# A change to a kernel

A Trainium2 kernel in raw Bass. Each change is traced through the code before it is run; then its result is given, and at the end why.

## The inputs

From the reference program:

~~~python
kernel_name = 'mk_conv_preact_d1_conv_nchw64_r2_933e22'
~~~

The reference program's inputs, by name, type and shape:

~~~text
x: float32 [4, 32, 128, 128]
L0_conv_qw: float32 [32, 32, 3, 3]
L0_conv_qb: float32 [32]
L0_conv_kw: float32 [32, 32, 3, 3]
L0_conv_kb: float32 [32]
L0_conv_vw: float32 [32, 32, 3, 3]
L0_conv_vb: float32 [32]
L0_conv_gq: float32 [128]
L0_conv_bq: float32 [128]
L0_conv_gk: float32 [128]
L0_conv_bk: float32 [128]
L0_conv_gv: float32 [128]
L0_conv_bv: float32 [128]
L0_conv_bias_table: float32 [225, 8]
L0_conv_proj_w: float32 [128, 128]
L0_conv_proj_b: float32 [128]
L0_conv_c1w: float32 [32, 32, 3, 3]
L0_conv_c1b: float32 [32]
L0_conv_c2w: float32 [32, 32, 3, 3]
L0_conv_c2b: float32 [32]
~~~

## The kernel

This version passes the check below. Parts that the changes do not touch are left out, as marked.

~~~python
from contextlib import ExitStack
import numpy as np
import concourse.bass as bass
from concourse import mybir
F32 = mybir.dt.float32
F16 = mybir.dt.float16
BF16 = mybir.dt.bfloat16
ALU = mybir.AluOpType
ACT = mybir.ActivationFunctionType
AX = mybir.AxisListType
RMAX = bass.bass_isa.ReduceOp.max
P = 128
B, C, IMG = 4, 32, 128
WIN = 16
TS = WIN // 2
TOK = TS * TS
E = 4 * C
HEADS = 8
HD = E // HEADS
HP = HEADS // 2
NROW = IMG // WIN
NWIN = IMG // WIN
PAIRS = NROW * NWIN // 2
G = IMG // 2
NT = G * G
HROWS = WIN + 2
HWIN = HROWS * TS
QKV = 3 * E
VW = 2 * HD + 1
GN_EPS = 1e-5
LN_EPS = 1e-5
SCALE = (C // HEADS) ** -0.5
# ... lines 33 to 40 stand in the diff
T2R = 8
T2N = G // T2R
def conv_attention(nc, x_al, x_sh, mask, wqkv, bqkv, bias_t, proj_t, vecs, w1, w2, ident, sel_mean, sel_ones, tok_ident, out):
    with ExitStack() as ctx:
        def sb(name, shape, dt=F32):
            return ctx.enter_context(nc.sbuf_tensor(name, shape, dt))
        def psum(name, shape, dt=F32):
            return ctx.enter_context(nc.psum_tensor(name, shape, dt))
        def sem(name):
            return ctx.enter_context(nc.semaphore(name))
# ... lines 51 to 55 left out
        ox_ps = psum("ox_ps", [P, 512])
        vec = sb("vec", [P, NVEC])
        idf = sb("idf", [P, P])
        selm = sb("selm", [P, P])
        tokid = sb("tokid", [P, TOK])
        maskt = sb("maskt", [P, HWIN])
        ones_f = sb("ones_f", [P, P])
        ones_b = sb("ones_b", [P, P], BF16)
        wst = sb("wst", [P, 4, QKV])
        w_hi = sb("w_hi", [P, 4, QKV], F16)
        w_lo = sb("w_lo", [P, 4, QKV], F16)
        bst = sb("bst", [P, QKV])
        b_parts = sb("b_parts", [P, QKV], BF16)
        b_tmp = sb("b_tmp", [P, QKV], BF16)
        biasS = sb("biasS", [P, 2, HP * TOK])
        projw = sb("projw", [P, P])
# ... lines 72 to 79 stand in the diff
        cqk = sb("cqk", [P, 4])
        qk_aff = sb("qk_aff", [P, 4])
        s_inv = sb("s_inv", [P, 1])
        neg_half = sb("neg_half", [P, 4])
        pbias = sb("pbias", [P, 1])
        wait_slot = sb("wait_slot", [P, 1])
        xst = sb("xst", [P, NT])
        gst = sb("gst", [P, 8, 6])
# ... lines 88 to 95 stand in the diff
        xnf = [sb(f"xnf{i}", [P, NWIN, HWIN]) for i in range(2)]
        x_hi = [sb(f"x_hi{i}", [P, 4, NWIN * TOK], F16) for i in range(2)]
        x_lo = [sb(f"x_lo{i}", [P, 4, NWIN * TOK], F16) for i in range(2)]
        ot = [sb(f"ot{i}", [P, 512]) for i in range(2)]
# ... lines 100 to 106 left out
        v_bd = [sb(f"v_bd{i}", [P, HP, 2, VW]) for i in range(8)]
# ... lines 108 to 111 left out
        on = [sb(f"on{i}", [P, 2, 2, HP, HD]) for i in range(2)]
        qk_t = [sb(f"qk_t{i}", [P, 2, 2 * P]) for i in range(2)]
        q_hi = [sb(f"q_hi{i}", [P, 4, 2, TOK], F16) for i in range(2)]
# ... lines 115 to 121 stand in the diff
        setup_pe = sem("setup_pe")
        weights_ready = sem("weights_ready")
        loaded_xst = sem("loaded_xst")
        loaded_xs = [sem(f"loaded_xs{i}") for i in range(2)]
        gn_chain = sem("gn_chain")
# ... lines 127 to 130 left out
        xr_begun = sem("xr_begun")
# ... lines 132 to 156 left out
        ot_copied = sem("ot_copied")
        proj_done = sem("proj_done")
        xr_added = sem("xr_added")
        c1_done = sem("c1_done")
        gelu_done = sem("gelu_done")
        h_border = sem("h_border")
        c2_done = sem("c2_done")
        xf_loaded = [sem(f"xf_loaded{i}") for i in range(2)]
        res_added = sem("res_added")
        ln_pow = sem("ln_pow")
        h_rows = sem("h_rows")
        h_raw = sem("h_raw")
        scores_bank = sem("scores_bank")
        y_ready = sem("y_ready")
# ... lines 171 to 177 left out
        def steps(e, b, step):
# ... lines 179 to 184 left out
            for i in EPILOGUE:
                step(i, b * PAIRS, b * (PAIRS // 2), b * NROW, b * (NROW // 2), 0)
        def at_offset(t, a):
            return t[:, a, :].rearrange("p (w i j) -> p w i j", w=NWIN, i=TS)
        def rows_under(t, a):
            g = t[:, :, :].rearrange("p w (i z j) -> p w i z j", z=2, j=TS)
            return g[:, :, a // 2:a // 2 + TS, a % 2, :]
        def by_head(y):
            return y.rearrange("p (y h x) -> p h y x", y=2, h=HEADS)
# ... lines 194 to 199 stand in the diff
        def images(e, image):
            with e.Fori(0, B - 1) as b:
                image(b, True)
            image(B - 1, False)
        def has(n):
            return 0 <= n < PAIRS
# ... lines 206 to 216 stand in the diff
                else:
                    sp.wait_ge(xn_done, b * NROW + 1)
                sp.dma_start(xs[r % 2][:, :, :], x_sh[b, :, r, :].rearrange("p (w t) -> p w t", w=NWIN)).then_inc(
                    loaded_xs[r % 2], 16)
            def image(b, followed):
                for r in range(2, NROW):
                    row(b, r)
                if followed:
                    sp.wait_ge(xr_begun, b + 2)
                    sp.dma_start(xst[:, :], x_al[b + 1]).then_inc(loaded_xst, 16)
                    row(b + 1, 0)
                    row(b + 1, 1)
                for t in range(T2N):
                    if t >= 2:
                        sp.wait_ge(y_ready, b * T2N + (t - 1) + 1)
                    else:
                        sp.wait_ge(y_ready, b * T2N + 1)
                    sp.dma_start(xf[t % 2][:, :], x_al[b, :, 512 * t:512 * (t + 1)]).then_inc(xf_loaded[t % 2], 16)
                    if t >= 1:
                        sp.wait_ge(y_ready, b * T2N + t + 1)
                        sp.dma_start(out[b, :, 512 * (t - 1):512 * t], yt[(t - 1) % 2][:, :]).then_inc(
                            stored[(t - 1) % 2], 16)
# ... lines 239 to 244 stand in the diff
            for i in range(2):
                sp.wait_ge(stored[i], 16 * B * T2N // 2 + 16)
        @block.vector
        def _(v):
            n = [0]
            def link(ins):
                n[0] += 1
                ins.then_inc(setup_dve, 1)
                v.wait_ge(setup_dve, n[0])
            v.memset(neg_half[:, :], -0.5).then_inc(xr_begun, 1)
            v.memset(wait_slot[:, :], 0.0).then_inc(xn_done, 1)
            v.memset(s_inv[:, :], 0.0).then_inc(res_added, RES0)
# ... lines 257 to 311 stand in the diff
                ins = v.bn_stats(gst[:, j, :], xst[:, 512 * j:512 * (j + 1)])
# ... lines 313 to 338 stand in the diff
                    v.wait_ge(xlo_done, (r0 + (r - 1)) * 4)
                v.scalar_tensor_tensor(
# ... lines 341 to 357 stand in the diff
                    if i % 4 == 0 and 2 <= (i + 8) // 4 < NROW:
                        row((i + 8) // 4, r0, rr0)
                    if i % 2 == 1 and has(i + 1):
# ... lines 361 to 374 left out
                        v.tensor_tensor(k_lo[h % 2][:, :], qk_t[h % 2][:, 1, :], k_hi[h % 2][:, :],
                                        ALU.subtract).then_inc(qk_split, 1)
                    if has(i + 4):
# ... lines 378 to 381 left out
                        for t in range(3):
                            ins = v.bn_stats(ln_st[m % 2][:, t, :], y_ps[m % 2][:, E * t:E * (t + 1)])
                        ins.then_inc(ln_stats, 1)
                        v.wait_ge(ln_stats, p0 + (m + 1))
                        v.tensor_copy(wait_slot[:, :], vec[:, 0:1])
                        for t in range(3):
                            ins = v.bn_aggr(ln_mv[m % 2][:, t, :], ln_st[m % 2][:, t, :])
                        ins.then_inc(ln_moments, 1)
# ... lines 390 to 396 stand in the diff
                        v.wait_ge(scores_done, p0 + (i + 1))
                        if i >= 4:
                            v.wait_ge(ptr_done, p0 + (i - 3))
                        v.scalar_tensor_tensor(sc[i % 4][:, :, :, :].rearrange("p (a h) w k -> p a (h w k)", a=2),
                                               s_ps[:, :, 0:256], s_inv[:, 0:1], biasS[:, :, :],
                                               ALU.mult, ALU.add).then_inc(biased, 1)
# ... lines 403 to 405 left out
                        v.tensor_reduce(mx[i % 2][:, :, :], sc[i % 4][:, :, :, :], AX.X, ALU.max).then_inc(maxed, 1)
                    if has(i - 2):
                        m = i - 2
                        v.wait_ge(pv_done, p0 + (m + 1))
                        v.reciprocal(rs[m % 2][:, :, :], o_ps[:, :, :, VW - 1]).then_inc(sums_inv, 1)
# ... lines 411 to 413 left out
                        for par in range(2):
                            q = slice(64 * par, 64 * par + 64)
                            ins = v.tensor_tensor(
                                on[m % 2][q, :, par, :, :],
                                o_ps[q, :, :, HD * par:HD * (par + 1)].rearrange("p h w d -> p w h d"),
                                rs[m % 2][q, :, :].rearrange("p h w -> p w h").unsqueeze(3).to_broadcast(
                                    [64, 2, HP, HD]),
# ... lines 421 to 430 stand in the diff
                border(b, BORDER1, 1)
                if followed:
# ... lines 433 to 449 stand in the diff
            scales(0)
            row(0, 0, 0, first=True)
            row(1, 0, 0, first=True)
# ... lines 453 to 461 stand in the diff
                for r in range(2):
                    for a in range(4):
                        part(r, a, b * PAIRS, b * NROW, first)
            def part(r, a, p0, r0, first=False):
                pool.wait_ge(xhi_done, (r0 + r) * 4 + a + 1)
                if r >= 2 or not first:
# ... lines 468 to 473 stand in the diff
                        m = i + 4
                        j = m % 2
                        pool.wait_ge(ln_moments, p0 + (m + 1))
                        if m >= 2:
                            pool.wait_ge(ln_v, p0 + (m - 1))
                        pool.tensor_tensor(ln_ve[j][:, :], ln_mv[j][:, :, 1], eps_y[:, :], ALU.add)
                        pool.tensor_scalar(ln_nm[j][:, :], ln_mv[j][:, :, 0], -1.0, None, ALU.mult).then_inc(
# ... lines 481 to 485 left out
                        pool.tensor_tensor(ln_nr[j][:, :], ln_nm[j][:, :], ln_rs[j][:, :], ALU.mult).then_inc(
                            ln_scales, 1)
                    if has(i):
                        pool.wait_ge(maxed, p0 + (i + 1))
                        pool.tensor_tensor(sc[i % 4][:, :, :, :], sc[i % 4][:, :, :, :],
                                           mx[i % 2][:, :, :].unsqueeze(3).to_broadcast([P, HP, 2, TOK]),
                                           ALU.subtract).then_inc(shifted, 1)
# ... lines 493 to 506 stand in the diff
                        part(r, a, b * PAIRS, b * NROW, first)
            def part(r, a, p0, r0, first=False):
                act.wait_ge(xn_done, r0 + (r + 1) + 1)
                if r >= 2 or not first:
# ... lines 511 to 521 stand in the diff
                        for a in parts_of[i % 4]:
                            part((i + 8) // 4, a, p0, r0)
                    if i % 2 == 0 and has(i + 2):
# ... lines 525 to 528 left out
                        for t in range(2):
                            ins = act.activation(qk_t[h % 2][:, t, :], t_ps[:, t, :, :].rearrange("p a n -> p (a n)"),
                                                 ACT.Identity, scale=qk_aff[:, 2 * t:2 * t + 1],
                                                 bias=qk_aff[:, 2 * t + 1:2 * t + 2])
                        ins.then_inc(qkt_done, 1)
                    if has(i - 1):
# ... lines 535 to 538 left out
                        act.activation(pt[m % 2][:, :, :], pt_ps[:, :, :], ACT.Copy).then_inc(pt_copied, 1)
                    if i % 4 == 2 and i >= 6:
                        r = (i - 6) // 4
                        act.wait_ge(ot_done, p0 + (4 * r + 4))
                        if r >= 2:
                            act.wait_ge(proj_done, r0 + (r - 1))
                        act.activation(ot[r % 2][:, :], ox_ps[:, :], ACT.Copy).then_inc(ot_copied, 1)
                    if has(i + 4):
# ... lines 547 to 551 left out
                        for t in range(2):
                            ins = act.activation(qk_n[j][:, t, :].rearrange("p (h y x) -> p h y x", h=HEADS, y=2),
                                                 by_head(y_ps[j][:, E * t:E * (t + 1)]), ACT.Identity,
                                                 scale=ln_rs[j][:, t:t + 1], bias=ln_nr[j][:, t:t + 1])
                        ins.then_inc(ln_qk, 1)
                        if m >= 8:
                            act.wait_ge(pv_done, p0 + (m - 7))
                        for w in range(2):
                            q = slice(64 * w, 64 * w + 64)
                            ins = act.activation(
                                v_bd[m % 8][q, :, w, 0:2 * HD].rearrange("p h (a y x) -> p h a y x", a=2, y=2),
                                y_ps[j][q, 2 * E:3 * E].rearrange("p (y h a x) -> p h a y x", y=2, h=HP, a=2),
                                ACT.Identity,
                                scale=ln_rs[j][q, 2:3], bias=ln_nr[j][q, 2:3])
                        ins.then_inc(ln_v, 1)
                    if has(i):
                        act.wait_ge(shifted, p0 + (i + 1))
                        act.activation(sc[i % 4][:, :, :, :], sc[i % 4][:, :, :, :], ACT.Exp).then_inc(exped, 1)
# ... lines 570 to 602 stand in the diff
                    pe.wait_ge(h_raw, b * RAW1 + (t - 1))
                elif t in (10, 11):
                    pe.wait_ge(biased, b * PAIRS + PAIRS)
                elif t == 12:
                    pe.wait_ge(gelu_done, b * T1N + 9)
                else:
# ... lines 609 to 625 stand in the diff
                        if s == 0:
                            pe.wait_ge(xlo_done, (r0 + (r + 1)) * 4)
                        if m >= 2:
                            pe.wait_ge(ln_v, p0 + (m - 1))
                        elif m == 0:
                            pe.wait_ge(res_added, b * T2N - 2 + RES0)
                        y = y_ps[m % 2][:, 0:QKV]
                        pe.matmul(y, ones_b[0:96, :], b_parts[0:96, :], start=True, stop=False)
                        for a in range(4):
                            cols = {0: slice(0, E // 2), 3: slice(E // 2, E)}.get(a, slice(0, E))
                            for xx, ww in ((x_hi, w_hi), (x_hi, w_lo), (x_lo, w_hi)):
                                ins = pe.matmul(y.rearrange("p (t e) -> p t e", t=3)[:, :, cols],
                                                xx[r % 2][:, a, P * s:P * (s + 1)],
                                                ww[:, a, :].rearrange("p (t e) -> p t e", t=3)[:, :, cols],
                                                start=False, stop=(a == 3 and xx is x_lo))
                        ins.then_inc(conv_done, 1)
                    for t in c1_in.get(i, ()):
                        c1(b, t)
                    if has(i + 3):
                        m = i + 3
                        pe.wait_ge(ln_qk, p0 + (m + 1))
                        if m % 2 == 0 and m >= 2:
                            pe.wait_ge(qkt_done, h0 + m // 2)
# ... lines 649 to 654 stand in the diff
                        if i == 0:
                            pe.wait_ge(res_added, b * T2N + RES0)
                        if i >= 1:
                            pe.wait_ge(biased, p0 + i)
                        for hp in range(HP):
                            rows = slice(32 * hp, 32 * hp + 32)
                            if hp >= 2:
                                pe.wait_ge(scores_bank, (p0 + i) * 2 + (hp - 1))
                            for w in range(2):
                                tok = slice(P * (i % 2) + TOK * w, P * (i % 2) + TOK * (w + 1))
                                c0 = (hp // 2) * 128 + TOK * w
                                for n, (qq, kk) in enumerate(((q_hi, k_hi), (q_hi, k_lo), (q_lo, k_hi))):
                                    ins = pe.matmul(s_ps[:, hp % 2, c0:c0 + TOK], qq[h % 2][rows, 2 * (i % 2) + w, :, :].rearrange("p a t -> p (a t)"),
                                                    kk[h % 2][rows, tok], start=(n == 0), stop=(n == 2))
                            if hp < 2:
                                ins.then_inc(scores_bank, 1)
                        ins.then_inc(scores_done, 1)
                    if has(i - 1):
# ... lines 673 to 679 left out
                        ins.then_inc(ptr_done, 1)
                    if has(i - 2):
# ... lines 682 to 689 left out
                        ins.then_inc(pv_done, 1)
                    if has(i - 3):
                        m = i - 3
                        pe.wait_ge(normed, p0 + (m + 1))
                        if m % 4 == 0 and m >= 4:
                            pe.wait_ge(xr_added, r0 + m // 4)
# ... lines 696 to 699 left out
                        ins.then_inc(ot_done, 1)
# ... lines 701 to 707 left out
                for t in range(T2N):
                    if t == 0:
                        pe.wait_ge(h_border, b * 2 + 1)
                    if T2R * (t + 1) + 1 > T1R * BORDER1:
                        pe.wait_ge(h_border, b * 2 + 2)
                    if 1 <= t < 4:
                        pe.wait_ge(gelu_done, b * T1N + (10 + t))
                    elif t >= 4:
# ... lines 716 to 724 stand in the diff
            images(pe, image)
def _phases(n):
    p = np.arange(P)
    return p // (2 * C), p // C % 2, p % C
def _group_weights(w, e_out, shift):
    py, px, ci = _phases(P)
    oy, ox, co = e_out
    wp = np.zeros((P, 4, len(co)), w.dtype)
# ... lines 733 to 761 left out
def _lay_out(inputs):
# ... lines 763 to 771 left out
    mask = np.repeat(np.stack([inside[:, c:c + 2 * TS:2] for c in range(4)]), C, axis=0).reshape(P, HWIN)
    e = np.arange(E)
    order = [hp for bank in range(2) for hp in range(bank, HP, 2)]
    hd, py, c4, px = np.unravel_index(e, (HEADS, 2, HD // 4, 2))
    f_nat = (hd * (HD // 4) + c4) * 4 + py * 2 + px
    py, hd, c4, px = np.unravel_index(e, (2, HEADS, HD // 4, 2))
# ... lines 778 to 780 left out
    r_v = np.concatenate([f_nat[HD * (2 * hp + par):HD * (2 * hp + par + 1)] for par in range(2) for hp in order])
    e_ph = _phases(P)
    e_m = e_ph[2] * 4 + e_ph[0] * 2 + e_ph[1]
    wqkv = np.concatenate([_row_weights(g["qw"], e_qk), _row_weights(g["kw"], e_qk), _row_weights(g["vw"], e_v)],
                          axis=2)
    bqkv = np.concatenate([g["qb"][e_qk[2]], g["kb"][e_qk[2]], g["vb"][e_v[2]]])
    bqkv = np.ascontiguousarray(np.broadcast_to(bqkv, (P, QKV)))
    w1 = _group_weights(g["c1w"], e_ph, (1, 1, -1))
    w2 = _group_weights(g["c2w"], e_ph, (-1, -1, 1))
    pos = np.stack(np.meshgrid(np.arange(TS), np.arange(TS), indexing="ij")).reshape(2, -1)
    rel = pos[:, :, None] - pos[:, None, :] + TS - 1
    full = g["bias_table"][rel[0] * (2 * TS - 1) + rel[1]]
    bias_t = np.stack([full[:, :, [2 * hp + par for hp in order]] for par in range(2)])
    bias_t = np.broadcast_to(bias_t.transpose(0, 1, 3, 2)[:, :, :, None, :], (2, TOK, HP, 2, TOK))
# ... lines 795 to 802 stand in the diff
    sel_ones[[0, 32, 64]] = 1.0
    tok_ident = np.tile(np.eye(TOK, dtype=np.float32), (2, 1))
    arrays = dict(x_al=x_al, x_sh=x_sh, mask=mask, wqkv=wqkv, bqkv=bqkv, bias_t=bias_t, proj_t=proj_t, vecs=vecs,
                  w1=w1, w2=w2, ident=ident, sel_mean=sel_mean, sel_ones=sel_ones, tok_ident=tok_ident)
    return {k: np.ascontiguousarray(v) for k, v in arrays.items()}, None
~~~

## The check

Each version is built for the chip and then run in the instruction-level simulator with its race detector on. The run must end, and the outputs must be finite and agree with the reference within bounds. A version can fail by a data race, a semaphore race, a deadlock, NaN or inf, wrong values, a read of memory that it has not written, or a refusal by the build. The simulator fills memory that was never written with NaN and refuses most reads of bytes that still belong to an earlier tile. The race detector takes semaphore waits and drains, with what follows from them, as order. Queue order serves between TensorE's matmuls and transposes, except in the row-tile case below; on another engine it does not order a compute instruction's write after an earlier compute instruction's read, whatever the distance. It also counts as data races, when nothing orders them, two engines on one PSUM bank and 32-partition quadrant, reads included; two matmuls from different row tiles of one tiling mode into one bank and quadrant; and two Pool instructions in which different Q7 cores both read or both write the same 16 partitions, the cores being counted from each operand's start partition. A wait on an engine's compute instruction covers its earlier compute instructions. Most reads of SBUF or PSUM bytes last written under another tensor's name are refused, padding included.

## Change 1, to the kernel above

~~~diff
--- before.py
+++ after.py
@@ -33,8 +33,10 @@
 XN_UP = 64.0
 W_TOP = 16.0
 QK_TOP = 8192.0
+F16_TOP = 60000.0
 LN_BOUND = float(E) ** 0.5
-GQ, BQ, GK, BK, EVEN, ODD, GV, BV, PB, C1B, C2B = range(11)
+GN_BOUND = float(IMG)
+GQ, BQ, GK, BK, GV, BV, PB, C1B, EVEN, ODD, C2B = range(11)
 NVEC = 11
 T1R = 5
 T1N = (G + 1) // T1R
@@ -72,8 +74,22 @@
         projg = sb("projg", [P, P])
         w1s = sb("w1s", [P, 4, P])
         w2s = sb("w2s", [P, 4, P])
-        amax = sb("amax", [P, 8])
-        amax_all = sb("amax_all", [P, 8])
+        w1_hi = sb("w1_hi", [P, 4, P], F16)
+        w1_lo = sb("w1_lo", [P, 4, P], F16)
+        w2_hi = sb("w2_hi", [P, 4, P], F16)
+        w2_lo = sb("w2_lo", [P, 4, P], F16)
+        A_VEC, A_PROJ, A_C1, A_C2 = 3, 11, 12, 13
+        amax = sb("amax", [P, 14])
+        amax_all = sb("amax_all", [P, 14])
+        vb = sb("vb", [P, 2])
+        bound = sb("bound", [P, 2])
+        up = sb("up", [P, 2])
+        wtop = sb("wtop", [P, 2])
+        w_up = sb("w_up", [P, 2])
+        y_up = sb("y_up", [P, 2])
+        y_down = sb("y_down", [P, 2])
+        c2_scale = sb("c2_scale", [P, 1])
+        x_down = sb("x_down", [P, 1])
         cw = sb("cw", [P, 3])
         sw = sb("sw", [P, 3])
         eps_y = sb("eps_y", [P, 3])
@@ -88,8 +104,12 @@
         gmv = sb("gmv", [P, 2])
         gm = sb("gm", [P, 8])
         maskr = sb("maskr", [P, HWIN])
-        xr = sb("xr", [P, G + 2, G + 2])
-        hgrid = sb("hgrid", [P, G + 1, G + 1])
+        xr = sb("xr", [P, G, G])
+        xr_hi = sb("xr_hi", [P, G + 2, G + 2], F16)
+        xr_lo = sb("xr_lo", [P, G + 2, G + 2], F16)
+        hst = [sb(f"hst{i}", [P, T1R, G + 1]) for i in range(6)]
+        h_hi = sb("h_hi", [P, G + 1, G + 1], F16)
+        h_lo = sb("h_lo", [P, G + 1, G + 1], F16)
         xf = [sb(f"xf{i}", [P, 512]) for i in range(2)]
         yt = [sb(f"yt{i}", [P, 512]) for i in range(2)]
         xs = [sb(f"xs{i}", [P, NWIN, HWIN]) for i in range(2)]
@@ -115,7 +135,20 @@
         q_lo = [sb(f"q_lo{i}", [P, 4, 2, TOK], F16) for i in range(2)]
         k_hi = [sb(f"k_hi{i}", [P, 2 * P], F16) for i in range(2)]
         k_lo = [sb(f"k_lo{i}", [P, 2 * P], F16) for i in range(2)]
+        loaded_qkv = sem("loaded_qkv")
         loaded_consts = sem("loaded_consts")
+        zeroed = sem("zeroed")
+        amax_done = sem("amax_done")
+        w_scaled = sem("w_scaled")
+        w_hi_done = sem("w_hi_done")
+        c_scales = sem("c_scales")
+        c_scaled = sem("c_scaled")
+        c_hi_done = sem("c_hi_done")
+        h_hi_done = sem("h_hi_done")
+        h_split = sem("h_split")
+        xr_hi_done = sem("xr_hi_done")
+        xr_split = sem("xr_split")
+        xf_biased = sem("xf_biased")
         setup_dve = sem("setup_dve")
         setup_pool = sem("setup_pool")
         setup_act = sem("setup_act")
@@ -194,6 +227,8 @@
         c1_in = {28: (0,), 29: (1,), 30: (2,), 31: (3,), 32: (4, 5), 33: (6, 7), 34: (8, 9), 35: (10,)}
         c1_bank = [c_ps[t % (2 if t < 8 else 4)] for t in range(T1N)]
         c2_bank = [c_ps[k] for k in (1, 2, 3, 0, 1, 0, 2, 3)]
+        split_in = {25: (0,), 26: (1,), 27: (2,), 28: (3,), 29: (4,), 30: (5,), 32: (6,)}
+        low_in = {32: (0, 1, 2, 3), 33: (4, 5), 34: (6, 7), 35: (8, 9)}
         RAW1 = 4
         BORDER1 = 10
         parts_of = ((0,), (1,), (2, 3), ())
@@ -206,11 +241,10 @@
         block = ctx.enter_context(nc.Block())
         @block.sync
         def _(sp):
-            for dst, src in ((vec, vecs), (idf, ident), (selm, sel_mean), (ones_f, sel_ones), (tokid, tok_ident),
-                             (maskt, mask), (wst, wqkv), (bst, bqkv), (biasS, bias_t), (projw, proj_t),
-                             (w1s, w1), (w2s, w2)):
-                full = tuple(slice(None) for _ in dst.shape)
-                sp.dma_start(dst[full], src).then_inc(loaded_consts, 16)
+            def load(dst, src, done):
+                sp.dma_start(dst[tuple(slice(None) for _ in dst.shape)], src).then_inc(done, 16)
+            for dst, src in ((vec, vecs), (wst, wqkv), (bst, bqkv), (ones_f, sel_ones)):
+                load(dst, src, loaded_qkv)
             def row(b, r):
                 if r >= 2:
                     sp.wait_ge(xn_done, b * NROW + r)
@@ -239,6 +273,9 @@
                 sp.wait_ge(y_ready, b * T2N + T2N + 1)
                 sp.dma_start(out[b, :, 512 * (T2N - 1):], yt[(T2N - 1) % 2][:, :]).then_inc(stored[(T2N - 1) % 2], 16)
             sp.dma_start(xst[:, :], x_al[0]).then_inc(loaded_xst, 16)
+            for dst, src in ((selm, sel_mean), (maskt, mask), (projw, proj_t), (w1s, w1), (w2s, w2), (idf, ident),
+                             (tokid, tok_ident), (biasS, bias_t)):
+                load(dst, src, loaded_consts)
             row(0, 0)
             row(0, 1)
             images(sp, image)
@@ -257,55 +294,70 @@
             v.memset(pbias[:, :], 0.0).then_inc(y_ready, 1)
             v.memset(maskr[:, :], 0.0).then_inc(stored[0], 16)
             v.memset(gm[:, :], 0.0).then_inc(stored[1], 16)
-            v.memset(xr[:, :, :], 0.0)
-            for t in v_bd:
-                v.memset(t[:, :, :, :], 0.0)
-            for t in on:
-                v.memset(t[:, :, :, :, :], 0.0)
-            link(v.memset(hgrid[:, :, :], 0.0))
-            for t in v_bd:
-                v.memset(t[0:64, :, 0, VW - 1:VW], 1.0)
-                v.memset(t[64:128, :, 1, VW - 1:VW], 1.0)
-            v.wait_ge(loaded_consts, 16 * 12)
+            v.wait_ge(loaded_qkv, 16 * 4)
             for t in range(3):
                 v.tensor_reduce(amax[:, t:t + 1], wst[:, :, E * t:E * (t + 1)], AX.XY, ALU.max,
                                 apply_absolute_value=True)
-            for j in range(4):
-                ins = v.tensor_reduce(amax[:, 3 + j:4 + j], vec[:, j:j + 1], AX.X, ALU.max, apply_absolute_value=True)
-            link(ins)
-            v.tensor_copy(ones_b[:, :], ones_f[:, :]).then_inc(weights_ready, 1)
+            v.tensor_reduce(amax[:, A_VEC:A_PROJ], vec[:, 0:C1B + 1].unsqueeze(2), AX.X, ALU.max,
+                            apply_absolute_value=True).then_inc(amax_done, 1)
+            v.tensor_copy(ones_b[:, :], ones_f[:, :])
             v.wait_ge(setup_pool, 1)
             link(v.tensor_scalar(sw[:, :], amax_all[:, 0:3], 1e-15, None, ALU.max))
             link(v.reciprocal(cw[:, :], sw[:, :]))
-            link(v.tensor_scalar(sw[:, :], cw[:, :], W_TOP, None, ALU.mult))
+            v.tensor_scalar(sw[:, :], cw[:, :], W_TOP, None, ALU.mult).then_inc(w_scaled, 1)
+            v.wait_ge(w_scaled, 1)
             link(v.tensor_scalar(cw[:, :], sw[:, :], XN_UP, None, ALU.mult))
-            link(v.tensor_tensor(eps_y[:, :], cw[:, :], cw[:, :], ALU.mult))
-            link(v.tensor_scalar(eps_y[:, :], eps_y[:, :], LN_EPS, None, ALU.mult))
-            for j in range(2):
-                g0 = 3 + 2 * j
-                link(v.tensor_scalar(cqk[:, j:j + 1], amax_all[:, g0:g0 + 1], LN_BOUND, 1e-15, ALU.mult, ALU.max))
-                link(v.tensor_tensor(cqk[:, 2 + j:3 + j], cqk[:, j:j + 1], amax_all[:, g0 + 1:g0 + 2], ALU.add))
-            link(v.reciprocal(cqk[:, 0:2], cqk[:, 2:4]))
-            link(v.tensor_scalar(cqk[:, 0:2], cqk[:, 0:2], QK_TOP, None, ALU.mult))
-            for j in range(2):
-                link(v.tensor_scalar(qk_aff[:, 2 * j:2 * j + 2], vec[:, 2 * j:2 * j + 2], cqk[:, j:j + 1], None,
-                                     ALU.mult))
-            link(v.tensor_tensor(s_inv[:, :], cqk[:, 2:3], cqk[:, 3:4], ALU.mult))
-            link(v.tensor_scalar(s_inv[:, :], s_inv[:, :], SCALE / (QK_TOP * QK_TOP), None, ALU.mult))
             for t in range(3):
                 cols = slice(E * t, E * (t + 1))
-                link(v.tensor_scalar(wst[:, :, cols], wst[:, :, cols], sw[:, t:t + 1], None, ALU.mult))
-                link(v.tensor_scalar(bst[:, cols], bst[:, cols], cw[:, t:t + 1], None, ALU.mult))
-            link(v.tensor_copy(w_hi[:, :, :], wst[:, :, :]))
-            link(v.tensor_tensor(w_lo[:, :, :], wst[:, :, :], w_hi[:, :, :], ALU.subtract))
+                v.tensor_scalar(bst[:, cols], bst[:, cols], cw[:, t:t + 1], None, ALU.mult)
+            link(v.tensor_tensor(eps_y[:, :], cw[:, :], cw[:, :], ALU.mult))
+            gb = amax_all[:, A_VEC:A_VEC + 4].rearrange("p (j k) -> p j k", k=2)
+            v.tensor_scalar(cqk[:, 0:2], gb[:, :, 0], LN_BOUND, 1e-15, ALU.mult, ALU.max)
+            link(v.tensor_scalar(eps_y[:, :], eps_y[:, :], LN_EPS, None, ALU.mult))
+            link(v.tensor_tensor(cqk[:, 2:4], cqk[:, 0:2], gb[:, :, 1], ALU.add))
+            link(v.reciprocal(cqk[:, 0:2], cqk[:, 2:4]))
+            v.tensor_tensor(s_inv[:, :], cqk[:, 2:3], cqk[:, 3:4], ALU.mult)
+            link(v.tensor_scalar(cqk[:, 0:2], cqk[:, 0:2], QK_TOP, None, ALU.mult))
+            v.tensor_scalar(s_inv[:, :], s_inv[:, :], SCALE / (QK_TOP * QK_TOP), None, ALU.mult)
+            for j in range(2):
+                v.tensor_scalar(qk_aff[:, 2 * j:2 * j + 2], vec[:, 2 * j:2 * j + 2], cqk[:, j:j + 1], None, ALU.mult)
+            for t in range(3):
+                cols = slice(E * t, E * (t + 1))
+                v.wait_ge(w_hi_done, t + 1)
+                v.scalar_tensor_tensor(w_lo[:, :, cols], wst[:, :, cols], sw[:, t:t + 1], w_hi[:, :, cols],
+                                       ALU.mult, ALU.subtract)
             for j in range(3):
                 link(v.tensor_copy(b_tmp[:, :], bst[:, :]))
-                link(v.tensor_copy(b_parts[32 * j:32 * j + 32, :], b_tmp[32 * j:32 * j + 32, :]))
+                v.tensor_copy(b_parts[32 * j:32 * j + 32, :], b_tmp[32 * j:32 * j + 32, :])
                 link(v.tensor_tensor(bst[:, :], bst[:, :], b_tmp[:, :], ALU.subtract))
-            link(v.tensor_scalar(projg[:, :], projw[:, :], vec[:, GV:GV + 1], None, ALU.mult))
-            v.wait_ge(setup_pe, 1)
-            link(v.tensor_tensor(pbias[:, :], ox_ps[:, 0:1], vec[:, PB:PB + 1], ALU.add))
-            v.tensor_copy(amax[:, 0:1], amax_all[:, 0:1]).then_inc(weights_ready, 1)
+            v.tensor_copy(wait_slot[:, :], vec[:, 0:1]).then_inc(weights_ready, 1)
+            v.wait_ge(loaded_consts, 16 * 8)
+            v.tensor_reduce(amax[:, A_PROJ:A_PROJ + 1], projw[:, :], AX.X, ALU.max, apply_absolute_value=True)
+            v.tensor_reduce(amax[:, A_C1:A_C1 + 1], w1s[:, :, :], AX.XY, ALU.max, apply_absolute_value=True)
+            v.tensor_reduce(amax[:, A_C2:A_C2 + 1], w2s[:, :, :], AX.XY, ALU.max, apply_absolute_value=True).then_inc(
+                amax_done, 1)
+            def conv_scales():
+                v.wait_ge(setup_pool, 2)
+                a_vec = lambda k: amax_all[:, A_VEC + k:A_VEC + k + 1]
+                v.tensor_scalar(wtop[:, :], amax_all[:, A_C1:A_C2 + 1], 1e-15, None, ALU.max)
+                link(v.scalar_tensor_tensor(vb[:, 0:1], a_vec(GV), LN_BOUND, a_vec(BV), ALU.mult, ALU.add))
+                v.reciprocal(w_up[:, :], wtop[:, :])
+                link(v.scalar_tensor_tensor(vb[:, 1:2], amax_all[:, A_PROJ:A_PROJ + 1], float(E), vb[:, 0:1],
+                                            ALU.mult, ALU.mult))
+                v.tensor_scalar(w_up[:, :], w_up[:, :], W_TOP, None, ALU.mult)
+                link(v.scalar_tensor_tensor(bound[:, 0:1], vb[:, 1:2], GN_BOUND, a_vec(PB), ALU.add, ALU.add))
+                link(v.tensor_scalar(bound[:, 1:2], bound[:, 0:1], wtop[:, 0:1], 9.0 * C, ALU.mult, ALU.mult))
+                link(v.tensor_scalar(bound[:, 1:2], bound[:, 1:2], a_vec(C1B), 1e-10, ALU.add, ALU.max))
+                link(v.reciprocal(up[:, :], bound[:, :]))
+                link(v.tensor_scalar(up[:, :], up[:, :], F16_TOP, None, ALU.mult))
+                v.tensor_scalar(x_down[:, :], bound[:, 0:1], 1.0 / F16_TOP, None, ALU.mult)
+                link(v.tensor_tensor(y_up[:, :], up[:, :], w_up[:, :], ALU.mult))
+                link(v.reciprocal(y_down[:, :], y_up[:, :]))
+                v.tensor_scalar(projg[:, :], projw[:, :], vec[:, GV:GV + 1], up[:, 0:1], ALU.mult, ALU.mult)
+                v.wait_ge(setup_pe, 1)
+                v.tensor_scalar(pbias[:, :], ox_ps[:, 0:1], vec[:, PB:PB + 1], up[:, 0:1], ALU.add, ALU.mult)
+                v.tensor_tensor(c2_scale[:, :], y_down[:, 1:2], up[:, 0:1], ALU.mult).then_inc(c_scales, 1)
+                v.wait_ge(c_scales, 1)
             def stats(b, j):
                 if j == 0:
                     v.wait_ge(loaded_xst, 16 * b + 16)
@@ -313,26 +365,27 @@
                 if j == 7:
                     ins.then_inc(gn_chain, 1)
             def moments(b):
-                v.wait_ge(gn_chain, b * 7 + 1)
+                v.wait_ge(gn_chain, b * 6 + 1)
                 v.tensor_copy(wait_slot[:, :], vec[:, 0:1])
                 v.bn_aggr(gmv[:, :], gst[:, :, :]).then_inc(gn_dve, 1)
             def scales(b):
                 v.wait_ge(gn_pe, b * 2 + 1)
                 v.tensor_copy(gm[:, 0:1], ox_ps[:, 0:1]).then_inc(gn_chain, 1)
-                v.wait_ge(gn_chain, b * 7 + 2)
+                v.wait_ge(gn_chain, b * 6 + 2)
                 v.tensor_tensor(gm[:, 1:2], gmv[:, 0:1], gm[:, 0:1], ALU.subtract).then_inc(gn_chain, 1)
-                v.wait_ge(gn_chain, b * 7 + 3)
+                v.wait_ge(gn_chain, b * 6 + 3)
                 v.scalar_tensor_tensor(gm[:, 2:3], gm[:, 1:2], gm[:, 1:2], gmv[:, 1:2], ALU.mult, ALU.add).then_inc(
                     gn_dve, 1)
                 v.wait_ge(gn_pe, b * 2 + 2)
                 v.tensor_scalar(gm[:, 3:4], ox_ps[:, 0:1], GN_EPS, None, ALU.add).then_inc(gn_dve, 1)
                 v.wait_ge(gn_pool, b + 1)
-                v.tensor_scalar(maskr[:, :], maskt[:, :], gm[:, 4:5], XN_UP, ALU.mult, ALU.mult).then_inc(gn_chain, 1)
-                v.tensor_tensor(gm[:, 5:6], gm[:, 0:1], gm[:, 4:5], ALU.mult).then_inc(gn_chain, 1)
-                v.wait_ge(gn_chain, b * 7 + 5)
+                v.tensor_scalar(maskr[:, :], maskt[:, :], gm[:, 4:5], XN_UP, ALU.mult, ALU.mult)
+                v.tensor_tensor(gm[:, 7:8], gm[:, 4:5], up[:, 0:1], ALU.mult).then_inc(gn_chain, 1)
+                v.wait_ge(gn_chain, b * 6 + 4)
+                v.tensor_tensor(gm[:, 5:6], gm[:, 0:1], gm[:, 7:8], ALU.mult).then_inc(gn_chain, 1)
+                v.wait_ge(gn_chain, b * 6 + 5)
                 v.tensor_tensor(gm[:, 6:7], pbias[:, :], gm[:, 5:6], ALU.subtract).then_inc(gn_chain, 1)
-                v.wait_ge(gn_chain, b * 7 + 6)
-                v.tensor_copy(gm[:, 7:8], gm[:, 6:7]).then_inc(gn_chain, 1)
+                v.wait_ge(gn_chain, b * 6 + 6)
             def row(r, r0, rr0, first=False):
                 v.wait_ge(loaded_xs[r % 2], (rr0 + (r // 2 + 1)) * 16)
                 if not first:
@@ -341,17 +394,25 @@
                     xnf[r % 2][:, :, :], xs[r % 2][:, :, :], gm[:, 0:1],
                     maskr[:, :].unsqueeze(1).to_broadcast([P, NWIN, HWIN]),
                     ALU.subtract, ALU.mult).then_inc(xn_done, 1)
+            def low(b, t):
+                v.wait_ge(h_hi_done, b * T1N + (t + 1))
+                rows = slice(T1R * t, T1R * (t + 1))
+                v.scalar_tensor_tensor(h_lo[:, rows, :], hst[t % 6][:, :, :], up[:, 1:2], h_hi[:, rows, :],
+                                       ALU.mult, ALU.subtract).then_inc(h_split, 1)
             def border(b, done, zeros):
-                v.wait_ge(gelu_done, b * T1N + done)
-                if done == T1N:
-                    rows, edge = slice(T1R * BORDER1, G + 1), hgrid[0:64, G:G + 1, :]
-                else:
-                    rows, edge = slice(0, T1R * BORDER1), hgrid[64:128, 0:1, :]
-                v.memset(edge, 0.0).then_inc(h_rows, 1)
+                v.wait_ge(h_split, b * T1N + done)
+                for h in (h_hi, h_lo):
+                    if done == T1N:
+                        rows, edge = slice(T1R * BORDER1, G + 1), h[0:64, G:G + 1, :]
+                    else:
+                        rows, edge = slice(0, T1R * BORDER1), h[64:128, 0:1, :]
+                    ins = v.memset(edge, 0.0)
+                ins.then_inc(h_rows, 1)
                 v.wait_ge(h_rows, b * 2 + zeros)
-                for q in range(4):
-                    out_of = 0 if q % 2 else G
-                    ins = v.memset(hgrid[32 * q:32 * q + 32, rows, out_of:out_of + 1], 0.0)
+                for h in (h_hi, h_lo):
+                    for q in range(4):
+                        out_of = 0 if q % 2 else G
+                        ins = v.memset(h[32 * q:32 * q + 32, rows, out_of:out_of + 1], 0.0)
                 ins.then_inc(h_border, 1)
             def image(b, followed):
                 def step(i, p0, h0, r0, rr0, row0):
@@ -390,7 +451,7 @@
                     if i % 4 == 3 and i >= 7:
                         r = (i - 7) // 4
                         v.wait_ge(proj_done, r0 + (r + 1))
-                        rows = xr[:, bass.ds((row0 + r) * TS + 1, TS), 1:G + 1].rearrange("p i (w j) -> p w i j", w=NWIN)
+                        rows = xr[:, bass.ds((row0 + r) * TS, TS), :].rearrange("p i (w j) -> p w i j", w=NWIN)
                         v.tensor_tensor(rows, rows, ox_ps[:, :].rearrange("p (w i j) -> p w i j", w=NWIN, i=TS),
                                         ALU.add).then_inc(xr_added, 1)
                     if has(i):
@@ -421,10 +482,12 @@
                                 ALU.mult)
                         ins.then_inc(normed, 1)
                     if i == 0:
-                        v.tensor_scalar(xr[:, 1:G + 1, 1:G + 1], xst[:, :].rearrange("p (i j) -> p i j", i=G),
-                                        gm[:, 4:5], gm[:, 6:7], ALU.mult, ALU.add).then_inc(xr_begun, 1)
+                        v.tensor_scalar(xr[:, :, :].rearrange("p i j -> p (i j)"), xst[:, :], gm[:, 7:8], gm[:, 6:7],
+                                        ALU.mult, ALU.add).then_inc(xr_begun, 1)
                     if i >= PAIRS - 4 and followed:
                         stats(b + 1, i - (PAIRS - 4))
+                    for t in low_in.get(i, ()):
+                        low(b, t)
                 steps(v, b, step)
                 if followed:
                     moments(b + 1)
@@ -433,17 +496,20 @@
                     scales(b + 1)
                     row(0, (b + 1) * NROW, (b + 1) * (NROW // 2), first=False)
                     row(1, (b + 1) * NROW, (b + 1) * (NROW // 2), first=False)
+                for t in range(BORDER1, T1N):
+                    low(b, t)
                 border(b, T1N, 2)
                 for t in range(T2N):
                     v.wait_ge(c2_done, b * T2N + (t + 1))
                     v.wait_ge(stored[t % 2], (b * (T2N // 2) + t // 2 + 1) * 16)
-                    v.scalar_tensor_tensor(yt[t % 2][:, :].rearrange("p (i j) -> p i j", i=T2R),
-                                           c2_bank[t].rearrange("p (i j) -> p i j", i=T2R), vec[:, C2B:C2B + 1],
-                                           xr[:, 1 + T2R * t:1 + T2R * (t + 1), 1:G + 1],
-                                           ALU.add, ALU.add).then_inc(res_added, 1)
+                    v.scalar_tensor_tensor(yt[t % 2][:, :], c2_bank[t], c2_scale[:, 0:1],
+                                           xr[:, T2R * t:T2R * (t + 1), :].rearrange("p i j -> p (i j)"),
+                                           ALU.mult, ALU.add).then_inc(res_added, 1)
                     v.wait_ge(res_added, b * T2N + (t + 1) + RES0)
-                    v.wait_ge(xf_loaded[t % 2], (b * (T2N // 2) + (t // 2 + 1)) * 16)
-                    v.tensor_tensor(yt[t % 2][:, :], yt[t % 2][:, :], xf[t % 2][:, :], ALU.add).then_inc(y_ready, 1)
+                    v.wait_ge(xf_biased, b * T2N + (t + 1))
+                    v.scalar_tensor_tensor(yt[t % 2][:, :], yt[t % 2][:, :], x_down[:, 0:1], xf[t % 2][:, :],
+                                           ALU.mult, ALU.add).then_inc(y_ready, 1)
+            conv_scales()
             for j in range(8):
                 stats(0, j)
             moments(0)
@@ -453,9 +519,32 @@
             images(v, image)
         @block.gpsimd
         def _(pool):
-            pool.wait_ge(setup_dve, 2)
-            pool.partition_all_reduce(amax_all[:, 0:7], amax[:, 0:7], P, RMAX).then_inc(setup_pool, 1)
-            pool.wait_ge(weights_ready, 2)
+            for t in v_bd:
+                pool.memset(t[:, :, :, :], 0.0)
+            for t in on:
+                pool.memset(t[:, :, :, :, :], 0.0)
+            for t in (xr_hi, xr_lo):
+                for k in (0, G + 1):
+                    pool.memset(t[:, k:k + 1, :], 0.0)
+                    ins = pool.memset(t[:, 1:G + 1, k:k + 1], 0.0)
+            ins.then_inc(zeroed, 1)
+            pool.wait_ge(zeroed, 1)
+            for t in v_bd:
+                pool.memset(t[0:64, :, 0, VW - 1:VW], 1.0)
+                ins = pool.memset(t[64:128, :, 1, VW - 1:VW], 1.0)
+            ins.then_inc(zeroed, 1)
+            pool.wait_ge(zeroed, 2)
+            pool.wait_ge(amax_done, 1)
+            pool.partition_all_reduce(amax_all[:, 0:A_PROJ], amax[:, 0:A_PROJ], P, RMAX).then_inc(setup_pool, 1)
+            pool.wait_ge(amax_done, 2)
+            pool.partition_all_reduce(amax_all[:, A_PROJ:A_C2 + 1], amax[:, A_PROJ:A_C2 + 1], P, RMAX).then_inc(
+                setup_pool, 1)
+            pool.wait_ge(c_scales, 1)
+            for j, w in enumerate((w1s, w2s)):
+                pool.tensor_scalar(w[:, :, :], w[:, :, :], w_up[:, j:j + 1], None, ALU.mult).then_inc(c_scaled, 1)
+            for j, (w, hi, lo) in enumerate(((w1s, w1_hi, w1_lo), (w2s, w2_hi, w2_lo))):
+                pool.wait_ge(c_hi_done, j + 1)
+                pool.tensor_tensor(lo[:, :, :], w[:, :, :], hi[:, :, :], ALU.subtract).then_inc(c_scaled, 1)
             def begin(b, first):
                 pool.wait_ge(gn_dve, b * 3 + 3)
                 pool.tensor_tensor(gm[:, 4:5], gm[:, 3:4], neg_half[:, 0:1], ALU.pow).then_inc(gn_pool, 1)
@@ -468,6 +557,11 @@
                     pool.wait_ge(conv_done, p0 + (4 * r - 4))
                 pool.tensor_tensor(at_offset(x_lo[r % 2], a), rows_under(xnf[r % 2], a),
                                    at_offset(x_hi[r % 2], a), ALU.subtract).then_inc(xlo_done, 1)
+            def split(b, r):
+                pool.wait_ge(xr_hi_done, b * NROW + (r + 1))
+                rows = slice(TS * r + 1, TS * (r + 1) + 1)
+                pool.tensor_tensor(xr_lo[:, rows, 1:G + 1], xr[:, TS * r:TS * (r + 1), :], xr_hi[:, rows, 1:G + 1],
+                                   ALU.subtract).then_inc(xr_split, 1)
             def image(b, followed):
                 def step(i, p0, h0, r0, rr0, row0):
                     if has(i + 4):
@@ -493,14 +587,25 @@
                     if 2 <= (i + 8) // 4 < NROW:
                         for a in parts_of[i % 4]:
                             part((i + 8) // 4, a, p0, r0)
+                    for r in split_in.get(i, ()):
+                        split(b, r)
                 steps(pool, b, step)
+                split(b, NROW - 1)
                 if followed:
                     begin(b + 1, False)
             begin(0, True)
             images(pool, image)
         @block.scalar
         def _(act):
-            act.wait_ge(weights_ready, 2)
+            act.wait_ge(w_scaled, 1)
+            for t in range(3):
+                cols = slice(E * t, E * (t + 1))
+                act.activation(w_hi[:, :, cols], wst[:, :, cols], ACT.Identity, scale=sw[:, t:t + 1]).then_inc(
+                    w_hi_done, 1)
+            for j, (w, hi) in enumerate(((w1s, w1_hi), (w2s, w2_hi))):
+                act.wait_ge(c_scaled, j + 1)
+                act.activation(hi[:, :, :], w[:, :, :], ACT.Copy).then_inc(c_hi_done, 1)
+            act.wait_ge(zeroed, 2)
             def begin(b, first):
                 for r in range(2):
                     for a in range(4):
@@ -511,11 +616,22 @@
                     act.wait_ge(conv_done, p0 + (4 * r - 4))
                 act.activation(at_offset(x_hi[r % 2], a), rows_under(xnf[r % 2], a), ACT.Copy).then_inc(
                     xhi_done, 1)
+            def gelu(b, t, src, **scaled):
+                act.activation(hst[t % 6][:, :, :], src, ACT.Gelu, **scaled).then_inc(gelu_done, 1)
+                act.wait_ge(gelu_done, b * T1N + (t + 1))
+                act.activation(h_hi[:, T1R * t:T1R * (t + 1), :], hst[t % 6][:, :, :], ACT.Identity,
+                               scale=up[:, 1:2]).then_inc(h_hi_done, 1)
+            def c1_tile(t):
+                return c1_bank[t][:, 0:T1R * (G + 1)].rearrange("p (i j) -> p i j", i=T1R)
             def c1_out(b, t):
-                rows = hgrid[:, T1R * t:T1R * (t + 1), :]
                 act.wait_ge(c1_done, b * T1N + (t + 1))
-                act.activation(rows, c1_bank[t][:, 0:T1R * (G + 1)].rearrange("p (i j) -> p i j", i=T1R), ACT.Gelu,
-                               bias=vec[:, C1B:C1B + 1]).then_inc(gelu_done, 1)
+                if t >= 6:
+                    act.wait_ge(h_split, b * T1N + (t - 5))
+                gelu(b, t, c1_tile(t), scale=y_down[:, 0:1], bias=vec[:, C1B:C1B + 1])
+            def split(b, r):
+                act.wait_ge(xr_added, b * NROW + (r + 1))
+                act.activation(xr_hi[:, TS * r + 1:TS * (r + 1) + 1, 1:G + 1], xr[:, TS * r:TS * (r + 1), :],
+                               ACT.Copy).then_inc(xr_hi_done, 1)
             def image(b, followed):
                 def step(i, p0, h0, r0, rr0, row0):
                     if 2 <= (i + 8) // 4 < NROW:
@@ -570,33 +686,41 @@
                     for t in c1_in.get(i, ()):
                         if t < RAW1:
                             act.wait_ge(c1_done, b * T1N + (t + 1))
-                            act.activation(hgrid[:, T1R * t:T1R * (t + 1), :],
-                                           c1_bank[t][:, 0:T1R * (G + 1)].rearrange("p (i j) -> p i j", i=T1R),
-                                           ACT.Identity, bias=vec[:, C1B:C1B + 1]).then_inc(h_raw, 1)
+                            act.activation(hst[t][:, :, :], c1_tile(t), ACT.Identity, scale=y_down[:, 0:1],
+                                           bias=vec[:, C1B:C1B + 1]).then_inc(h_raw, 1)
                         else:
                             if t == RAW1:
                                 act.wait_ge(h_raw, b * RAW1 + RAW1)
                                 for u in range(RAW1):
-                                    rows = hgrid[:, T1R * u:T1R * (u + 1), :]
-                                    act.activation(rows, rows, ACT.Gelu).then_inc(gelu_done, 1)
+                                    gelu(b, u, hst[u][:, :, :])
                             c1_out(b, t)
+                    for r in split_in.get(i, ()):
+                        split(b, r)
                 steps(act, b, step)
+                split(b, NROW - 1)
                 for t in range(11, T1N):
                     c1_out(b, t)
                 if followed:
                     begin(b + 1, False)
+                for t in range(T2N):
+                    act.wait_ge(xf_loaded[t % 2], (b * (T2N // 2) + (t // 2 + 1)) * 16)
+                    act.activation(xf[t % 2][:, :], xf[t % 2][:, :], ACT.Identity, bias=vec[:, C2B:C2B + 1]).then_inc(
+                        xf_biased, 1)
             begin(0, True)
             images(act, image)
         @block.tensor
         def _(pe):
-            pe.wait_ge(loaded_consts, 16 * 12)
+            pe.wait_ge(loaded_consts, 16 * 8)
             pe.matmul(ox_ps[:, 0:1], projw[:, :], vec[:, BV:BV + 1], start=True, stop=True).then_inc(setup_pe, 1)
-            pe.wait_ge(weights_ready, 2)
+            pe.wait_ge(weights_ready, 1)
+            pe.wait_ge(zeroed, 2)
             def mean_of_phases(b, n, of):
                 pe.wait_ge(gn_dve, b * 3 + n)
                 pe.matmul(ox_ps[:, 0:1], selm[:, :], of, start=True, stop=True).then_inc(gn_pe, 1)
             def c1(b, t):
-                pe.wait_ge(xr_added, b * NROW + min((T1R * (t + 1) - 1) // TS, NROW - 1) + 1)
+                if t == 0:
+                    pe.wait_ge(c_scaled, 4)
+                pe.wait_ge(xr_split, b * NROW + min((T1R * (t + 1) - 1) // TS, NROW - 1) + 1)
                 if t < 2:
                     pe.wait_ge(ln_v, b * PAIRS + PAIRS - 1 + t)
                 elif t - 2 < RAW1:
@@ -609,17 +733,13 @@
                     pe.wait_ge(gelu_done, b * T1N + (t - 1))
                 for a in range(4):
                     ay, ax = a // 2, a % 2
-                    ins = pe.matmul(c1_bank[t][:, 0:T1R * (G + 1)], w1s[:, a, :],
-                                    xr[:, T1R * t + ay:T1R * (t + 1) + ay, ax:ax + G + 1],
-                                    start=(a == 0), stop=(a == 3))
+                    for n, (ww, xx) in enumerate(((w1_hi, xr_hi), (w1_hi, xr_lo), (w1_lo, xr_hi))):
+                        ins = pe.matmul(c1_bank[t][:, 0:T1R * (G + 1)], ww[:, a, :],
+                                        xx[:, T1R * t + ay:T1R * (t + 1) + ay, ax:ax + G + 1],
+                                        start=(a == 0 and n == 0), stop=(a == 3 and n == 2))
                 ins.then_inc(c1_done, 1)
             def image(b, followed):
                 def step(i, p0, h0, r0, rr0, row0):
-                    if i % 4 == 3 and i >= 7:
-                        r = (i - 7) // 4
-                        pe.wait_ge(ot_copied, r0 + (r + 1))
-                        pe.matmul(ox_ps[:, :], projg[:, :], ot[r % 2][:, :], start=True, stop=True).then_inc(
-                            proj_done, 1)
                     if has(i + 4):
                         m = i + 4
                         r, s = m // 4, m % 4
@@ -649,6 +769,11 @@
                         for t in range(2):
                             ins = pe.transpose(t_ps[:, t, m % 2, :], qk_n[m % 2][:, t, :], idf[:, :])
                         ins.then_inc(tr_done, 1)
+                    if i % 4 == 3 and i >= 7:
+                        r = (i - 7) // 4
+                        pe.wait_ge(ot_copied, r0 + (r + 1))
+                        pe.matmul(ox_ps[:, :], projg[:, :], ot[r % 2][:, :], start=True, stop=True).then_inc(
+                            proj_done, 1)
                     if has(i):
                         h = i // 2
                         pe.wait_ge(qk_split, h0 + (h + 1))
@@ -716,9 +841,10 @@
                         pe.wait_ge(res_added, b * T2N + (1, 4, 2, 3)[t - 4] + RES0)
                     for a in range(4):
                         ay, ax = a // 2, a % 2
-                        ins = pe.matmul(c2_bank[t], w2s[:, a, :],
-                                        hgrid[:, T2R * t + ay:T2R * (t + 1) + ay, ax:ax + G],
-                                        start=(a == 0), stop=(a == 3))
+                        for n, (ww, hh) in enumerate(((w2_hi, h_hi), (w2_hi, h_lo), (w2_lo, h_hi))):
+                            ins = pe.matmul(c2_bank[t], ww[:, a, :],
+                                            hh[:, T2R * t + ay:T2R * (t + 1) + ay, ax:ax + G],
+                                            start=(a == 0 and n == 0), stop=(a == 3 and n == 2))
                     ins.then_inc(c2_done, 1)
             mean_of_phases(0, 1, gmv[:, 0:1])
             mean_of_phases(0, 2, gm[:, 2:3])
@@ -795,8 +921,8 @@
     bias_t = np.ascontiguousarray(bias_t).reshape(P, 2, HP * TOK)
     proj_t = np.ascontiguousarray(g["proj_w"][e_m][:, r_v].T)
     even = (e // HD % 2 == 0).astype(np.float32)
-    vecs = np.stack([g["gq"][f_nat], g["bq"][f_nat], g["gk"][f_nat], g["bk"][f_nat], even, 1 - even, g["gv"][r_v], g["bv"][r_v],
-                     g["proj_b"][e_m], g["c1b"][e_ph[2]], g["c2b"][e_ph[2]]], axis=1)
+    vecs = np.stack([g["gq"][f_nat], g["bq"][f_nat], g["gk"][f_nat], g["bk"][f_nat], g["gv"][r_v], g["bv"][r_v],
+                     g["proj_b"][e_m], g["c1b"][e_ph[2]], even, 1 - even, g["c2b"][e_ph[2]]], axis=1)
     ident = np.eye(P, dtype=np.float32)
     sel_mean = (e[:, None] % C == e[None, :] % C).astype(np.float32) / 4
     sel_ones = np.zeros((P, P), np.float32)
~~~

### Trace

1. The diff in order.
 - Constants: `F16_TOP`, `GN_BOUND`; `vec` columns reordered.
 - Buffers: f16 halves of w1, w2, xr and h; `hst` x6; small scale tiles; `amax` 14 wide; `xr` shrinks to [P, 64, 64].
 - New semaphores, among them `loaded_qkv`, `zeroed`, `amax_done`, `c_scales`, `h_split`, `xr_split`, `xf_biased`.
 - `split_in` and `low_in` tables.
 - SP: `loaded_consts` split into two load groups.
 - DVE: setup rewritten, `conv_scales`, `gn_chain` 7 to 6 per image, `low`, `border` on two tensors, scaled residual.
 - Pool: memsets, two all-reduces, weight low halves, `split`.
 - ACT: `w_hi`, conv high halves, `gelu`, `split`, `xf` bias.
 - PE: waits changed, three-product convolutions, projection matmul moved.
 - Host: `vecs` order.

2. Columns. `GQ..C1B` are 0..7, `EVEN` 8, `ODD` 9, `C2B` 10; the `np.stack` order agrees. `vec[:, 0:C1B + 1].unsqueeze(2)` reduces to 8 values for `amax[:, 3:11]`. `gb` yields (GQ, BQ) and (GK, BK). The shapes match.

3. SBUF growth: xr 17424 to 16384, its halves 17424, hst 7800, the h halves equal the old 16900, conv weights 4096. That is about 28 KiB; the visible buffers sum near 170 KiB, clear of the roughly 208 KiB usable.

4. Load counts. `loaded_qkv` gets vec, wst, bst, ones_f: 4 x 16, as DVE waits. `loaded_consts` gets selm, maskt, projw, w1s, w2s, idf, tokid, biasS: 8 x 16, as DVE and PE wait. Which engine reads which group before its wait? DVE has waited on the first group. ACT reads wst after `w_scaled`, which follows DVE's wait. Pool comes after `amax_done`.

5. PE remains. Its opening is `pe.wait_ge(loaded_consts, 16 * 8)` and then `pe.matmul(ox_ps[:, 0:1], projw[:, :], vec[:, BV:BV + 1], ...)`. projw belongs to `loaded_consts`, but vec is now loaded with `load(dst, src, loaded_qkv)`. `weights_ready`, which would carry DVE's wait on `loaded_qkv`, is waited for only after this matmul. Does anything else order the vec DMA before the read? SP issues vec first, then wst, bst, ones_f, xst and the eight constants, with no `wait_ge` between them. The Trainium skill's page on DMA says that two DMAs through the same engine or queue are not ordered in their writes and that completion is not FIFO per issuing engine; only the full count on a DMA's own semaphore shows that its data landed. So 128 on `loaded_consts` says nothing of vec. Formerly vec counted toward the 16 * 12 that PE awaited. This read of vec is unordered with the DMA write.

6. Setup chain on DVE. `sw`, `cw` and `sw` again are separated by `link` and the `w_scaled` wait. The bst scaling is covered by the link on `eps_y`. The first `cqk` write is covered by the next link. The `b_tmp` rewrite follows a linked subtract that comes after the `b_parts` copy. `w_lo` waits `w_hi_done` t+1. In `conv_scales`, wtop and vb are covered by one link, and bound, up, y_up and y_down each follow a link. No unordered pair appears here.

7. Scales. The conv1 accumulator carries up0*w_up0, undone by `y_down[:, 0:1]`. Conv2 carries up1*w_up1, and `c2_scale` brings it to up0, matching xr (through gm7, pbias and projg). `x_down` is 1/up0. With bound0 at 128 plus the projection term, f16 stays at or below 60000. The values are consistent.

8. Pool memsets. `t[64:128, ...]` counts its cores from partition 64, so core 0 writes where core 4 wrote earlier; `pool.wait_ge(zeroed, 1)` separates them, and `zeroed` 2 precedes the all-reduce. The borders of xr_hi and xr_lo, corners included, are zeroed, and PE waits `zeroed` 2. That closes it.

9. `gn_chain` per image: stats 1, gm0 2, gm1 3, gm7 4, gm5 5, gm6 6; the waits at 6b+1 to 6b+6 agree. maskr precedes the gm7 increment, so its wait covers maskr.

10. Can ACT and DVE lock over `h_split`? ACT's tile 6 (step 33) needs `h_split` 1, from DVE's step 32 `low(0)`, which needs ACT's step 32 gelu of hst[0]. Tile 10 (step 35) needs 5, from step 33. Tiles 11 and 12 need 6 and 7, from step 34. `low(8)` and `low(9)` at step 35 need ACT's step 34. No cycle. hst[0] rewritten at tile 6 is guarded by that same wait; at the next image ACT waits `c1_done`, after PE's second `h_border` wait.

11. `xr_split`: tile 0 at step 28 needs 1 (step 25), tile 9 at step 34 needs 7 (step 32), tiles 11 and 12 need 8, after the steps. Keys 25 to 27 must lie in EPILOGUE, whose definition is left out; the row condition `(i + 8) // 4 < NROW` changes at 24, which suits a loop ending at 23. The verdict does not rest on it.

12. Moved projection. At step 35 `c1(10)` needs `xr_split` 7 and `biased` 32, neither of which needs this projection. The matmul still precedes the `ox_ps` writes of the has(i - 3) block. No wait circle.

13. Conv2: tile 5 reads rows 40..48, within the 50 rows of the first border; tile 6 reads up to row 56 and waits for the second. For xf, ACT waits `xf_loaded` and DVE `xf_biased`, and SP reloads after `y_ready`. The next image's xr rewrite follows `c2_done`, and so the split reads.

14. Forecast: the one open edge is vec at PE's first matmul. It lies at the start on every schedule, whatever the values turn out to be, because `loaded_consts` no longer includes vec. A data race between the vec DMA and the TensorE read is expected. The remaining doubt is whether the detector treats DMAs of one queue as ordered.

Verdict before the run: it fails with a data race (chance of passing: 24 in 100).

### Result

The version passed the check.

## Why change 1 passed

A near version failed with a data race:

~~~text
RaceCondition: Serialization hazard (Pool instruction with Q7 core 0 writing SBUF partitions 64-79 then Pool instruction with Q7 core 4 writing SBUF partitions 64-79): the earlier instruction is Pool instruction #38 and engine Pool is only synchronized with Pool instructions through #22 when the current instruction issues; two Q7 cores both reading, or both writing, the same 16 SBUF partitions at the same time can corrupt data and hang the Pool engine (seen on trn2 hardware). Make the Pool engine wait for the earlier instruction's completion before it issues the current one.
Earlier instruction:
[cut]
~~~

From that version to this one:

~~~diff
--- before.py
+++ after.py
@@ -534,4 +534,5 @@
                 ins = pool.memset(t[64:128, :, 1, VW - 1:VW], 1.0)
             ins.then_inc(zeroed, 1)
+            pool.wait_ge(zeroed, 2)
             pool.wait_ge(amax_done, 1)
             pool.partition_all_reduce(amax_all[:, 0:A_PROJ], amax[:, 0:A_PROJ], P, RMAX).then_inc(setup_pool, 1)
~~~

The easiest place to break is Pool's setup. `pool.memset(t[64:128, :, 1, VW - 1:VW], 1.0)` starts at partition 64, so Q7 core 0 serves partitions 64-79. The `pool.partition_all_reduce(amax_all[:, 0:A_PROJ], ...)` starts at partition 0, so core 4 serves them. `pool.wait_ge(zeroed, 2)` puts the memset's completion before it.

The near version lacks only that line. Its message has core 0 writing 64-79 (Pool instruction #38), then core 4 writing them, with Pool synchronized only through #22. The gap of 16 equals the memsets of 1.0, two for each of eight `v_bd` tiles, which follow `pool.wait_ge(zeroed, 1)`. The later instruction is likely the first all-reduce. `pool.wait_ge(amax_done, 1)` gives no cover, since DVE awaits no Pool work before that increment. The deciding rule is the message's: two cores writing the same 16 partitions need a completion wait. Before the change DVE did these memsets.

The vec read also holds. By the Trainium skill's DMA page, each engine's semaphore increment lands after every earlier write from that SDMA engine, across queues. vec and all eight later constants have 128 partitions, so each uses 16 engines, and 128 on `loaded_consts` covers vec.

On a chip. No chip run of this version is shown, and a pass in the simulator leaves that open.

The trace in hindsight. Step 5 went wrong. It took "completion is not FIFO per issuing engine" as covering `vec[:, BV:BV + 1]` behind `pe.wait_ge(loaded_consts, 16 * 8)`, without counting the SDMA engines. The page's counterexample is a later DMA on one engine behind an earlier one on 16. Here `vec`, `selm`, `maskt`, `projw`, `w1s`, `w2s`, `idf`, `tokid` and `biasS` all span `P` = 128 partitions, and `load` issues them on SP with vec first. Each of the 16 engines' strongly ordered increments therefore follows its vec write. The page's warning about a dependent DMA on the same queue concerns issuing without a semaphore wait, which is another case. Step 14 repeated the error for every schedule. The passing version still has this edge; it is ordered, and no fault.

Step 8 named both `zeroed` waits, but gave the core overlap only for the first; for the second it noted the position without saying that the all-reduce's core 4 meets core 0's memset. Step 10 has one slip: tile 11 needs `h_split` 6, which `low(5)` gives at step 33, and only tile 12's 7 comes from step 34; its finding of no cycle stands. The other steps' counts stand.

To carry over. When a load moves to another semaphore, count how many SDMA engines it and the awaited later DMAs use before calling the read unordered. When memsets starting at partition 64 move to Pool, check for a completion wait before the next Pool instruction that starts at partition 0 and reaches partition 64 or beyond.
